# Conditioned linear attention, adapter projection and sparse gated feed-forward, in tiles

A Trainium2 kernel in raw Bass, and a series of changes to it. Each change is traced through the code, then its result is given.

The kernel walks over TILES column tiles of 512 rows and pipelines them by one tile: in `step(i)` the front part (conditioning, attention, output projection, adapter) of tile i + 1 runs among the gated feed-forward of tile i. The tensor engine makes every matrix product in eight PSUM banks, two each for `gate_ps`, `up_ps`, `down_ps` and `front_ps`, with most operands split into a high and a low part. The scalar engine makes the high parts, the activations, the magnitudes and the copy `x1_held`; the vector engine makes the low parts, the scans, the two-of-four selection from `mag` through `beats` into `sparse`, and the sum `y`. The sync queue loads `xrow`, `bdiag` and `xcol` and stores `y`. Each engine has its own instruction stream, and counting semaphores such as `sparse_made`, `down_made`, `held`, `y_made` and `y_stored` carry all order between streams and between vector instructions that share a buffer.

## The inputs

The reference program's inputs, by name, type and shape:

~~~text
x: float32 [128, 32, 256]
itok_B_1_198: int32 [128]
itok_B_0_6: int32 [128]
L0_cond_weights: float32 [200, 32, 32]
L0_attn_W_qkv: float32 [768, 256]
L0_attn_W_out: float32 [256, 256]
L0_cond2_W: float32 [256, 256]
L0_cond2_A: float32 [8, 16, 256]
L0_cond2_Bm: float32 [8, 256, 16]
L0_cond2_scalings: float32 [8]
L0_ffn_w_gate: float32 [256, 1024]
L0_ffn_w_up: float32 [256, 1024]
L0_ffn_w_down: float32 [1024, 256]
~~~

## The kernel

This version passes the check below.

~~~python
from contextlib import ExitStack
import concourse.bass as bass
from concourse import mybir
F32 = mybir.dt.float32
F32R = mybir.dt.float32r
BF16 = mybir.dt.bfloat16
I32 = mybir.dt.int32
U32 = mybir.dt.uint32
ALU = mybir.AluOpType
ACT = mybir.ActivationFunctionType
P = 128
ATTN_EPS = 1e-09
def adaln_attn_ffn(
    nc: bass.Bass,
    x_rows: bass.AP,
    x_cols: bass.AP,
    cond_idx: bass.AP,
    adapter_idx: bass.AP,
    cond_w: bass.AP,
    w_qkv: bass.AP,
    w_out: bass.AP,
    w_ada: bass.AP,
    lora_a: bass.AP,
    lora_b: bass.AP,
    lora_scale: bass.AP,
    lora_id: bass.AP,
    w_gate: bass.AP,
    w_up: bass.AP,
    w_down: bass.AP,
    y_cols: bass.AP,
):
    ROWS, T = x_rows.shape
    B = cond_idx.shape[0]
    C = ROWS // B
    NT = 512
    TILES = ROWS // NT
    KH = T // P
    GRP = NT // P
    BPG = P // C
    BPT = NT // C
    MEMB = w_gate.shape[1]
    QB = w_gate.shape[2] // P
    NB = QB * MEMB
    HEAD_SCALE = 16 ** -0.5
    assert KH == 2 and MEMB == 4 and QB == 2 and lora_b.shape[0] == P and B == P
    FRONT = ["cond0", "cond1", "q0", "k0", "q1", "k1", "v0", "v1", "out0", "out1", "xa", "ada0", "ada1"]
    BANK = {"cond0": 0, "cond1": 1, "q0": 0, "k0": 1, "q1": 0, "k1": 1, "v0": 0, "v1": 1,
            "out0": 0, "out1": 1, "xa": 0, "ada0": 1, "ada1": 0}
    FREED = ["cond0", "cond1", "v0", "v1", "out0", "out1", "xa", "ada0", "ada1"]
    NF, NV = len(FRONT), len(FREED)
    def made(t, name):
        return NF * t + FRONT.index(name) + 1
    def freed(t, name):
        return NV * t + FREED.index(name) + 1
    ctx = ExitStack()
    with ctx:
        def sb(name, shape, dt=F32):
            return ctx.enter_context(nc.sbuf_tensor(name, shape, dt))
        def bank(name):
            return ctx.enter_context(nc.psum_tensor(name, [P, NT], F32))
        def sem(name):
            return ctx.enter_context(nc.semaphore(name))
        qkv_hi, qkv_lo = (sb(f"qkv_{s}", [P, KH, 3 * T], F32R) for s in ("hi", "lo"))
        wo_hi, wo_lo = (sb(f"wo_{s}", [P, KH, T], F32R) for s in ("hi", "lo"))
        wa_hi, wa_lo = (sb(f"wa_{s}", [P, KH, T], F32R) for s in ("hi", "lo"))
        la_hi, la_lo = (sb(f"la_{s}", [P, KH, P], F32R) for s in ("hi", "lo"))
        lb_hi, lb_lo = (sb(f"lb_{s}", [P, T], F32R) for s in ("hi", "lo"))
        gate_hi, gate_lo = (sb(f"gate_{s}", [P, KH, MEMB, QB * P], F32R) for s in ("hi", "lo"))
        up_hi, up_lo = (sb(f"up_{s}", [P, KH, MEMB, QB * P], F32R) for s in ("hi", "lo"))
        wd = sb("wd", [P, QB, MEMB, T])
        hid = sb("hid", [P, QB, MEMB, NT])
        sparse = sb("sparse", [P, QB, MEMB, NT])
        raw_gate = hid[:, 0].rearrange("p j n -> p (j n)").rearrange("p (h j q) -> p h j q", h=KH, j=MEMB)
        raw_up = hid[:, 1].rearrange("p j n -> p (j n)").rearrange("p (h j q) -> p h j q", h=KH, j=MEMB)
        raw_s = sparse[:, :].rearrange("p m j n -> p (m j n)")
        at = 0
        raws = []
        for n in (KH * 3 * T, KH * T, KH * T, KH * P, T):
            raws.append(raw_s[:, at:at + n])
            at += n
        raw_qkv, raw_wo, raw_wa, raw_la = (r.rearrange("p (h n) -> p h n", h=KH) for r in raws[:4])
        raw_lb = raws[4]
        xrow = sb("xrow", [P, GRP, T])
        bdiag = sb("bdiag", [P, GRP, P])
        xcol = sb("xcol", [P, KH, NT])
        xc_hi, xc_lo = (sb(f"xc_{s}", [P, KH, NT], F32R) for s in ("hi", "lo"))
        expo = sb("expo", [P, 2, NT])
        phi = sb("phi", [P, 4, NT])
        kvs = sb("kvs", [P, KH, NT])
        kcs = sb("kcs", [P, KH, NT])
        x1 = sb("x1", [P, KH, NT])
        x1_hi, x1_lo = (sb(f"x1_{s}", [P, KH, NT], F32R) for s in ("hi", "lo"))
        xa = sb("xa", [P, NT])
        xa_hi, xa_lo = (sb(f"xa_{s}", [P, NT], F32R) for s in ("hi", "lo"))
        h2_hi, h2_lo = (sb(f"h2_{s}", [P, KH, NT], F32R) for s in ("hi", "lo"))
        silu = sb("silu", [P, 2, NT])
        mag = sb("mag", [P, QB, MEMB, NT])
        beats = sb("beats", [P, 2, 2, NT], BF16)
        inner = sb("inner", [P, 2, NT], BF16)
        wins = sb("wins", [P, NT], BF16)
        x1_held = sb("x1_held", [P, KH, NT])
        y = sb("y", [P, KH, NT])
        carry = sb("carry", [P, NT])
        cidx = sb("cidx", [P, 1], I32)
        aidx = sb("aidx", [P, B], I32)
        lscale = sb("lscale", [P, 1])
        lid = sb("lid", [P, 1])
        lmask = sb("lmask", [P, B])
        gathered = hid[:, 0].rearrange("p j n -> p (j n)")[:, 0:C * C]
        w_sel = nc.dram_tensor("w_sel", (B, C * C), F32).ap()
        gate_ps = [bank(f"gate_ps{n}") for n in range(2)]
        up_ps = [bank(f"up_ps{n}") for n in range(2)]
        down_ps = [bank(f"down_ps{n}") for n in range(KH)]
        front_ps = [bank(f"front_ps{n}") for n in range(2)]
        idx_in = sem("idx_in")
        gather_in = sem("gather_in")
        gather_out = sem("gather_out")
        bdiag_zero = sem("bdiag_zero")
        tables_in = sem("tables_in")
        qkv_in, wproj_in, gate_in, up_in, wd_in = (sem(f"{n}_in") for n in ("qkv", "wproj", "gate", "up", "wd"))
        w_hi_ready = sem("w_hi_ready")
        w_ready = sem("w_ready")
        tables_ready = sem("tables_ready")
        mask_ready = sem("mask_ready")
        xrow_in, bdiag_in, xcol_in = sem("xrow_in"), sem("bdiag_in"), sem("xcol_in")
        front_made = sem("front_made")
        front_freed = sem("front_freed")
        phi_parts = sem("phi_parts")
        phi_made = sem("phi_made")
        xc_hi_made, at_hi_made, x1_hi_made, xa_hi_made, h2_hi_made = (
            sem(f"{n}_hi_made") for n in ("xc", "at", "x1", "xa", "h2"))
        attn_step = [sem(f"attn_step{d}") for d in range(KH)]
        at_ready, x1_ready, xa_ready = sem("at_ready"), sem("x1_ready"), sem("xa_ready")
        gu_made = sem("gu_made")
        silu_made = sem("silu_made")
        hid_made = sem("hid_made")
        mag_made = sem("mag_made")
        sel_step = sem("sel_step")
        sparse_made = sem("sparse_made")
        down_made = sem("down_made")
        y_made = sem("y_made")
        y_stored = sem("y_stored")
        held = sem("held")
        SPLITS = [
            (raw_qkv[:, 0], qkv_hi[:, 0], qkv_lo[:, 0], qkv_in, 16),
            (raw_qkv[:, 1], qkv_hi[:, 1], qkv_lo[:, 1], qkv_in, 16),
            (raw_wo, wo_hi, wo_lo, wproj_in, 64),
            (raw_wa, wa_hi, wa_lo, wproj_in, 64),
            (raw_la, la_hi, la_lo, wproj_in, 64),
            (raw_lb, lb_hi, lb_lo, wproj_in, 64),
            (raw_gate[:, 0], gate_hi[:, 0], gate_lo[:, 0], gate_in, 16),
            (raw_gate[:, 1], gate_hi[:, 1], gate_lo[:, 1], gate_in, 16),
            (raw_up[:, 0], up_hi[:, 0], up_lo[:, 0], up_in, 16),
            (raw_up[:, 1], up_hi[:, 1], up_lo[:, 1], up_in, 16),
        ]
        QKV_SPLIT, PROJ_SPLIT, ALL_SPLIT = 2, 6, len(SPLITS)
        block = ctx.enter_context(nc.Block())
        @block.sync
        def _(sp):
            xrow_v = x_rows.rearrange("(n g p) t -> n p g t", g=GRP, p=P)
            xcol_v = x_cols.rearrange("(h p) (n r) -> n p h r", p=P, r=NT)
            wsel_v = w_sel.rearrange("(n g j) (c d) -> n j c g d", g=GRP, j=BPG, c=C)
            y_v = y_cols.rearrange("(h p) (n r) -> n p h r", p=P, r=NT)
            def load_front(t):
                if not (isinstance(t, int) and t == 0):
                    sp.wait_ge(front_made, made(t - 1, "cond1"))
                sp.dma_start(xrow[:], xrow_v[t]).then_inc(xrow_in, 16)
                for j in range(BPG):
                    sp.dma_start(bdiag[C * j:C * (j + 1), :, C * j:C * (j + 1)], wsel_v[t, j]).then_inc(bdiag_in, 16)
            def load_xcol(t, stored=None):
                if not (isinstance(t, int) and t == 0):
                    taken = freed(t - 1, "out1")
                    if stored is not None:
                        taken, stored = sp.snap(taken), sp.snap(16 * stored)
                        sp.wait_ge(y_stored, stored)
                    sp.wait_ge(front_freed, taken)
                sp.dma_start(xcol[:], xcol_v[t]).then_inc(xcol_in, 16)
            def store(i):
                sp.wait_ge(y_made, KH * (i + 1))
                sp.dma_start(y_v[i], y[:]).then_inc(y_stored, 16)
            sp.dma_start(cidx[:], cond_idx).then_inc(idx_in, 16)
            sp.dma_start(xrow[:], xrow_v[0]).then_inc(xrow_in, 16)
            sp.dma_start(raw_qkv, w_qkv.rearrange("(h p) n -> p h n", p=P)).then_inc(qkv_in, 16)
            sp.wait_ge(gather_in, 16)
            sp.dma_start(w_sel, gathered).then_inc(gather_out, 16)
            sp.wait_ge(gather_out, 16)
            sp.wait_ge(bdiag_zero, 1)
            for j in range(BPG):
                sp.dma_start(bdiag[C * j:C * (j + 1), :, C * j:C * (j + 1)], wsel_v[0, j]).then_inc(bdiag_in, 16)
            load_xcol(0)
            sp.dma_start(raw_gate, w_gate.rearrange("(h p) j q -> p h j q", p=P)).then_inc(gate_in, 16)
            sp.dma_start(raw_up, w_up.rearrange("(h p) j q -> p h j q", p=P)).then_inc(up_in, 16)
            sp.dma_start(wd[:], w_down.rearrange("(m p) (j n) -> p m j n", p=P, j=MEMB)).then_inc(wd_in, 16)
            load_front(1)
            load_xcol(1)
            with sp.Fori(1, TILES - 1) as i:
                load_front(i + 1)
                store(i - 1)
                load_xcol(i + 1, stored=i)
            store(TILES - 2)
            store(TILES - 1)
            sp.wait_ge(y_stored, 16 * TILES)
        @block.gpsimd
        def _(pool):
            nc.gpsimd.memset(bdiag[:], 0.0).then_inc(bdiag_zero, 1)
            pool.wait_ge(idx_in, 16)
            nc.gpsimd.indirect_dma_start(
                out=gathered, out_offset=None, in_=cond_w,
                in_offset=bass.IndirectOffsetOnAxis(ap=cidx[:, 0:1].bitcast(U32), axis=0)).then_inc(gather_in, 16)
            nc.gpsimd.memset(carry[:], 1.0).then_inc(tables_ready, 1)
            pool.wait_ge(tables_ready, 1)
            nc.gpsimd.memset(carry[:].rearrange("p (b l) -> p b l", l=C)[:, :, 0:1], 0.0).then_inc(tables_ready, 1)
        @block.tensor
        def _(pe):
            def split_product(ps, terms, start=True, stop=True):
                for n, (w_hi, w_lo, v_hi, v_lo) in enumerate(terms):
                    nc.tensor.matmul(ps, w_hi, v_lo, start=start and n == 0, stop=False)
                    nc.tensor.matmul(ps, w_lo, v_hi, start=False, stop=False)
                    last = nc.tensor.matmul(ps, w_hi, v_hi, start=False, stop=stop and n == len(terms) - 1)
                return last
            def cond(t):
                pe.wait_ge(xrow_in, 16 * (t + 1))
                pe.wait_ge(bdiag_in, 16 * BPG * (t + 1))
                if not (isinstance(t, int) and t == 0):
                    pe.wait_ge(front_freed, freed(t - 1, "ada1"))
                for h in range(KH):
                    for g in range(GRP):
                        last = nc.tensor.matmul(front_ps[h][:, P * g:P * (g + 1)], xrow[:, g, P * h:P * (h + 1)],
                                                bdiag[:, g, :], start=True, stop=True)
                    last.then_inc(front_made, 1)
            def project(part, d):
                col = T * part + P * d
                bnk = BANK["qkv"[part] + str(d)]
                split_product(front_ps[bnk][:], [
                    (qkv_hi[:, k, col:col + P], qkv_lo[:, k, col:col + P], xc_hi[:, k], xc_lo[:, k])
                    for k in range(KH)]).then_inc(front_made, 1)
            def qk(t):
                pe.wait_ge(front_freed, freed(t, "cond1"))
                project(0, 0)
                project(1, 0)
                pe.wait_ge(phi_parts, 4 * t + 1)
                project(0, 1)
                pe.wait_ge(phi_parts, 4 * t + 2)
                project(1, 1)
            def v(t):
                pe.wait_ge(phi_parts, 4 * t + 3)
                project(2, 0)
                pe.wait_ge(phi_parts, 4 * t + 4)
                project(2, 1)
            def out_proj(t):
                pe.wait_ge(at_ready, KH * (t + 1))
                for h in range(KH):
                    split_product(front_ps[BANK[f"out{h}"]][:], [
                        (wo_hi[:, k, P * h:P * (h + 1)], wo_lo[:, k, P * h:P * (h + 1)], xc_hi[:, k], xc_lo[:, k])
                        for k in range(KH)]).then_inc(front_made, 1)
            def lora_in(t):
                pe.wait_ge(x1_ready, KH * (t + 1))
                split_product(front_ps[BANK["xa"]][:], [
                    (la_hi[:, k], la_lo[:, k], x1_hi[:, k], x1_lo[:, k]) for k in range(KH)]).then_inc(front_made, 1)
            def adapted(t):
                for h in range(KH):
                    cols = slice(P * h, P * (h + 1))
                    ps = front_ps[BANK[f"ada{h}"]][:]
                    if h:
                        pe.wait_ge(xa_ready, t + 1)
                    split_product(ps, [(wa_hi[:, k, cols], wa_lo[:, k, cols], x1_hi[:, k], x1_lo[:, k])
                                       for k in range(KH)], stop=False)
                    if not h:
                        pe.wait_ge(xa_ready, t + 1)
                    split_product(ps, [(lb_hi[:, cols], lb_lo[:, cols], xa_hi[:], xa_lo[:])],
                                  start=False).then_inc(front_made, 1)
            def gate_up(i, b, first=False):
                m, j = divmod(b, MEMB)
                cols = slice(P * m, P * (m + 1))
                if not (first and b < 2):
                    pe.wait_ge(silu_made, NB * i + b - 1)
                split_product(gate_ps[b % 2][:], [
                    (gate_hi[:, k, j, cols], gate_lo[:, k, j, cols], h2_hi[:, k], h2_lo[:, k])
                    for k in range(KH)]).then_inc(gu_made, 1)
                if not (first and b < 2):
                    pe.wait_ge(hid_made, NB * i + b - 1)
                split_product(up_ps[b % 2][:], [
                    (up_hi[:, k, j, cols], up_lo[:, k, j, cols], h2_hi[:, k], h2_lo[:, k])
                    for k in range(KH)]).then_inc(gu_made, 1)
            def down(i, m):
                if m == 0:
                    pe.wait_ge(held, i + 1)
                for j in range(MEMB):
                    pe.wait_ge(sparse_made, NB * i + MEMB * m + j + 1)
                    for h in range(KH):
                        last = nc.tensor.matmul(down_ps[h][:], wd[:, m, j, P * h:P * (h + 1)], sparse[:, m, j],
                                                start=(m == 0 and j == 0), stop=(m == QB - 1 and j == MEMB - 1))
                    last.then_inc(down_made, 1)
            def step(i, first=False, last=False):
                if not last:
                    cond(i + 1)
                if not first:
                    down(i - 1, 0)
                pe.wait_ge(front_freed, freed(i, "ada1"))
                gate_up(i, 0, first)
                if not last:
                    qk(i + 1)
                gate_up(i, 1, first)
                if not last:
                    v(i + 1)
                if not first:
                    down(i - 1, 1)
                for b in (2, 3, 4, 5):
                    gate_up(i, b, first)
                if not last:
                    out_proj(i + 1)
                gate_up(i, 6, first)
                if not last:
                    lora_in(i + 1)
                gate_up(i, 7, first)
                if not last:
                    adapted(i + 1)
            cond(0)
            pe.wait_ge(w_ready, QKV_SPLIT)
            qk(0)
            v(0)
            pe.wait_ge(w_ready, PROJ_SPLIT)
            out_proj(0)
            lora_in(0)
            adapted(0)
            pe.wait_ge(w_ready, ALL_SPLIT)
            step(0, first=True)
            pe.wait_ge(wd_in, 16)
            with pe.Fori(1, TILES - 1) as i:
                step(i)
            step(TILES - 1, last=True)
            down(TILES - 1, 0)
            down(TILES - 1, 1)
        @block.scalar
        def _(act):
            def split_weight(n):
                raw, hi, _, arrived, count = SPLITS[n]
                act.wait_ge(arrived, count)
                nc.scalar.copy(hi[:] if len(hi.shape) < 3 else hi[:, :], raw).then_inc(w_hi_ready, 1)
            def cond_hi(t):
                for h in range(KH):
                    act.wait_ge(front_made, made(t, f"cond{h}"))
                    nc.scalar.copy(xc_hi[:, h], front_ps[h][:]).then_inc(xc_hi_made, 1)
            def phi_terms(t, s):
                ps = front_ps[s % 2][:]
                act.wait_ge(front_made, made(t, FRONT[2 + s]))
                if s >= 2:
                    act.wait_ge(phi_made, 4 * t + s - 1)
                elif not (isinstance(t, int) and t == 0):
                    act.wait_ge(phi_made, 4 * t + s - 1)
                nc.scalar.activation(expo[:, s % 2], ps, ACT.Exp)
                if s == 0 and not (isinstance(t, int) and t == 0):
                    act.wait_ge(at_ready, KH * t)
                nc.scalar.activation(phi[:, s], ps, ACT.Relu).then_inc(phi_parts, 1)
            def attn_hi(t, d):
                act.wait_ge(attn_step[d], 7 * (t + 1))
                act.wait_ge(front_made, made(t, "v1"))
                nc.scalar.copy(xc_hi[:, d], kvs[:, d]).then_inc(at_hi_made, 1)
            def x1_hi_part(t, h):
                act.wait_ge(front_freed, freed(t, f"out{h}"))
                nc.scalar.copy(x1_hi[:, h], x1[:, h]).then_inc(x1_hi_made, 1)
            def xa_hi_part(t):
                act.wait_ge(front_freed, freed(t, "xa"))
                nc.scalar.copy(xa_hi[:], xa[:]).then_inc(xa_hi_made, 1)
            def h2_hi_part(t, h):
                act.wait_ge(front_made, made(t, f"ada{h}"))
                nc.scalar.copy(h2_hi[:, h], front_ps[BANK[f"ada{h}"]][:]).then_inc(h2_hi_made, 1)
            def silu_gate(i, b, first=False):
                act.wait_ge(gu_made, 2 * (NB * i + b) + 1)
                if not (first and b < 2):
                    act.wait_ge(hid_made, NB * i + b - 1)
                nc.scalar.activation(silu[:, b % 2], gate_ps[b % 2][:], ACT.Silu).then_inc(silu_made, 1)
            def magnitude(i, b):
                m, j = divmod(b, MEMB)
                act.wait_ge(hid_made, NB * i + b + 1)
                nc.scalar.activation(mag[:, m, j], hid[:, m, j], ACT.Abs).then_inc(mag_made, 1)
            def hold_x1(i):
                act.wait_ge(y_made, KH * i)
                nc.scalar.copy(x1_held[:], x1[:]).then_inc(held, 1)
            def step(i, first=False, last=False):
                t = i + 1
                if not last:
                    cond_hi(t)
                silu_gate(i, 0, first)
                magnitude(i, 0)
                if not last:
                    for s in range(4):
                        phi_terms(t, s)
                silu_gate(i, 1, first)
                magnitude(i, 1)
                hold_x1(i)
                silu_gate(i, 2, first)
                magnitude(i, 2)
                if not last:
                    attn_hi(t, 0)
                silu_gate(i, 3, first)
                magnitude(i, 3)
                silu_gate(i, 4, first)
                magnitude(i, 4)
                if not last:
                    attn_hi(t, 1)
                silu_gate(i, 5, first)
                magnitude(i, 5)
                if not last:
                    x1_hi_part(t, 0)
                    x1_hi_part(t, 1)
                silu_gate(i, 6, first)
                magnitude(i, 6)
                if not last:
                    xa_hi_part(t)
                silu_gate(i, 7, first)
                magnitude(i, 7)
                if not last:
                    h2_hi_part(t, 0)
                    h2_hi_part(t, 1)
            act.dma_start(raw_wo, w_out.rearrange("(h p) n -> p h n", p=P)).then_inc(wproj_in, 16)
            act.dma_start(raw_wa, w_ada.rearrange("(h p) n -> p h n", p=P)).then_inc(wproj_in, 16)
            act.dma_start(raw_la, lora_a.rearrange("(h p) n -> p h n", p=P)).then_inc(wproj_in, 16)
            act.dma_start(raw_lb, lora_b).then_inc(wproj_in, 16)
            act.dma_start(aidx[:], adapter_idx.to_broadcast([P, B])).then_inc(tables_in, 16)
            act.dma_start(lscale[:], lora_scale).then_inc(tables_in, 16)
            act.dma_start(lid[:], lora_id).then_inc(tables_in, 16)
            for n in range(PROJ_SPLIT):
                split_weight(n)
            cond_hi(0)
            for s in range(4):
                phi_terms(0, s)
            for n in range(PROJ_SPLIT, ALL_SPLIT):
                split_weight(n)
            attn_hi(0, 0)
            attn_hi(0, 1)
            x1_hi_part(0, 0)
            x1_hi_part(0, 1)
            xa_hi_part(0)
            h2_hi_part(0, 0)
            h2_hi_part(0, 1)
            step(0, first=True)
            with act.Fori(1, TILES - 1) as i:
                step(i)
            step(TILES - 1, last=True)
        @block.vector
        def _(dve):
            def f32(ap):
                return ap.bitcast(F32)
            def split_weight(n):
                raw, hi, lo, _, _ = SPLITS[n]
                dve.wait_ge(w_hi_ready, n + 1)
                nc.vector.tensor_tensor(lo[:, :], raw, f32(hi[:, :]), ALU.subtract).then_inc(w_ready, 1)
            def cond_lo(t):
                for h in range(KH):
                    dve.wait_ge(xc_hi_made, KH * t + h + 1)
                    nc.vector.tensor_tensor(xc_lo[:, h], front_ps[h][:], f32(xc_hi[:, h]),
                                            ALU.subtract).then_inc(front_freed, 1)
            def phi_sum(t, s):
                dve.wait_ge(phi_parts, 4 * t + s + 1)
                nc.vector.scalar_tensor_tensor(phi[:, s], expo[:, s % 2], 1.0, phi[:, s],
                                               ALU.min, ALU.add).then_inc(phi_made, 1)
            def kv_scan(t, d):
                dve.wait_ge(phi_made, 4 * t + 2 * d + 2)
                nc.vector.tensor_tensor_scan(kcs[:, d], carry[:], phi[:, 2 * d + 1], 0.0,
                                             ALU.mult, ALU.add).then_inc(attn_step[d], 1)
                dve.wait_ge(front_made, made(t, f"v{d}"))
                nc.vector.tensor_tensor(kvs[:, d], phi[:, 2 * d + 1], front_ps[d][:],
                                        ALU.mult).then_inc(front_freed, 1)
                dve.wait_ge(front_freed, freed(t, f"v{d}"))
                nc.vector.tensor_tensor_scan(kvs[:, d], carry[:], kvs[:, d], 0.0,
                                             ALU.mult, ALU.add).then_inc(attn_step[d], 1)
            def ratio_terms(t, d):
                dve.wait_ge(attn_step[d], 7 * t + 1)
                nc.vector.tensor_tensor(kcs[:, d], phi[:, 2 * d], kcs[:, d], ALU.mult).then_inc(attn_step[d], 1)
                dve.wait_ge(attn_step[d], 7 * t + 2)
                nc.vector.tensor_tensor(kvs[:, d], phi[:, 2 * d], kvs[:, d], ALU.mult).then_inc(attn_step[d], 1)
                dve.wait_ge(attn_step[d], 7 * t + 3)
                nc.vector.tensor_scalar(kcs[:, d], kcs[:, d], ATTN_EPS, None, ALU.add).then_inc(attn_step[d], 1)
            def invert(t, d):
                dve.wait_ge(attn_step[d], 7 * t + 5)
                nc.vector.reciprocal(kcs[:, d], kcs[:, d]).then_inc(attn_step[d], 1)
            def ratio(t, d):
                dve.wait_ge(attn_step[d], 7 * t + 6)
                nc.vector.tensor_tensor(kvs[:, d], kvs[:, d], kcs[:, d], ALU.mult).then_inc(attn_step[d], 1)
            def attn_lo(t, d):
                dve.wait_ge(at_hi_made, KH * t + d + 1)
                nc.vector.tensor_tensor(xc_lo[:, d], kvs[:, d], f32(xc_hi[:, d]), ALU.subtract).then_inc(at_ready, 1)
            def residual(t, h):
                dve.wait_ge(xcol_in, 16 * (t + 1))
                dve.wait_ge(front_made, made(t, f"out{h}"))
                if not (isinstance(t, int) and t == 0):
                    dve.wait_ge(held, t)
                nc.vector.scalar_tensor_tensor(x1[:, h], front_ps[BANK[f"out{h}"]][:], HEAD_SCALE, xcol[:, h],
                                               ALU.mult, ALU.add).then_inc(front_freed, 1)
            def x1_lo_part(t, h):
                dve.wait_ge(x1_hi_made, KH * t + h + 1)
                nc.vector.tensor_tensor(x1_lo[:, h], x1[:, h], f32(x1_hi[:, h]), ALU.subtract).then_inc(x1_ready, 1)
            def mask_lora(t):
                dve.wait_ge(front_made, made(t, "xa"))
                own = lmask[:, bass.ds(t * BPT, BPT)].unsqueeze(2).to_broadcast([P, BPT, C])
                nc.vector.tensor_tensor(xa[:].rearrange("p (b l) -> p b l", l=C),
                                        front_ps[BANK["xa"]][:].rearrange("p (b l) -> p b l", l=C),
                                        own, ALU.mult).then_inc(front_freed, 1)
            def xa_lo_part(t):
                dve.wait_ge(xa_hi_made, t + 1)
                nc.vector.tensor_tensor(xa_lo[:], xa[:], f32(xa_hi[:]), ALU.subtract).then_inc(xa_ready, 1)
            def h2_lo_part(t, h):
                dve.wait_ge(h2_hi_made, KH * t + h + 1)
                nc.vector.tensor_tensor(h2_lo[:, h], front_ps[BANK[f"ada{h}"]][:], f32(h2_hi[:, h]),
                                        ALU.subtract).then_inc(front_freed, 1)
            def hidden(i, b):
                m, j = divmod(b, MEMB)
                dve.wait_ge(silu_made, NB * i + b + 1)
                dve.wait_ge(gu_made, 2 * (NB * i + b) + 2)
                nc.vector.tensor_tensor(hid[:, m, j], silu[:, b % 2], up_ps[b % 2][:], ALU.mult).then_inc(hid_made, 1)
            SEL = 9
            def select_compare(i, m):
                base = SEL * (QB * i + m)
                dve.wait_ge(mag_made, NB * i + MEMB * (m + 1))
                if not (isinstance(i, int) and i == 0 and m == 0):
                    dve.wait_ge(sparse_made, NB * i + MEMB * m)
                pairs = mag[:, m].rearrange("p (a b) n -> p a b n", b=2)
                nc.vector.tensor_tensor(inner[:], pairs[:, :, 0], pairs[:, :, 1], ALU.is_ge).then_inc(sel_step, 1)
                nc.vector.tensor_tensor(beats[:, 0], mag[:, m, 0:2], mag[:, m, 2:4], ALU.is_ge).then_inc(sel_step, 1)
                nc.vector.tensor_tensor(beats[:, 1, 0], mag[:, m, 0], mag[:, m, 3], ALU.is_ge).then_inc(sel_step, 1)
                nc.vector.tensor_tensor(beats[:, 1, 1], mag[:, m, 1], mag[:, m, 2], ALU.is_ge).then_inc(sel_step, 1)
                return base
            def select_count(i, m):
                base = SEL * (QB * i + m)
                dve.wait_ge(sel_step, base + 1)
                nc.vector.tensor_scalar(inner[:], inner[:], 3.0, None, ALU.mult).then_inc(sel_step, 1)
                dve.wait_ge(sel_step, base + 4)
                nc.vector.tensor_tensor(beats[:, 0], beats[:, 0], beats[:, 1], ALU.add).then_inc(sel_step, 1)
                dve.wait_ge(sel_step, base + 6)
                nc.vector.tensor_tensor(wins[:], beats[:, 0, 0], beats[:, 0, 1], ALU.add).then_inc(sel_step, 1)
            def select_rank(i, m):
                base = SEL * (QB * i + m)
                both = wins[:].unsqueeze(1).to_broadcast([P, 2, NT])
                dve.wait_ge(sel_step, base + 7)
                nc.vector.tensor_tensor(beats[:, 0], both, inner[:], ALU.add).then_inc(sel_step, 1)
                nc.vector.tensor_tensor(beats[:, 1], both, inner[:], ALU.subtract).then_inc(sel_step, 1)
            def select_keep(i, m):
                base = SEL * (QB * i + m)
                dve.wait_ge(sel_step, base + 9)
                for j, (rank, bound, op) in enumerate([
                        (beats[:, 0, 0], 4.0, ALU.is_ge), (beats[:, 1, 0], 1.0, ALU.is_ge),
                        (beats[:, 1, 1], 0.0, ALU.is_le), (beats[:, 0, 1], 3.0, ALU.is_le)]):
                    nc.vector.scalar_tensor_tensor(sparse[:, m, j], rank, bound, hid[:, m, j],
                                                   op, ALU.mult).then_inc(sparse_made, 1)
            def result(i, last=False):
                for h in range(KH):
                    dve.wait_ge(down_made, NB * (i + 1))
                    dve.wait_ge(held, i + 1)
                    if last and not h:
                        dve.wait_ge(y_stored, 16 * i)
                    nc.vector.tensor_tensor(y[:, h], down_ps[h][:], x1_held[:, h], ALU.add).then_inc(y_made, 1)
            def step(i, first=False, last=False):
                t = i + 1
                if not last:
                    cond_lo(t)
                if not first:
                    select_compare(i - 1, 1)
                hidden(i, 0)
                if not first:
                    select_count(i - 1, 1)
                if not last:
                    phi_sum(t, 0)
                    phi_sum(t, 1)
                if not first:
                    select_rank(i - 1, 1)
                if not last:
                    phi_sum(t, 2)
                    phi_sum(t, 3)
                hidden(i, 1)
                if not first:
                    select_keep(i - 1, 1)
                if not last:
                    kv_scan(t, 0)
                    kv_scan(t, 1)
                    ratio_terms(t, 0)
                    invert(t, 0)
                if not first:
                    result(i - 1)
                hidden(i, 2)
                if not last:
                    ratio(t, 0)
                    ratio_terms(t, 1)
                    attn_lo(t, 0)
                hidden(i, 3)
                if not last:
                    invert(t, 1)
                hidden(i, 4)
                if not last:
                    ratio(t, 1)
                select_compare(i, 0)
                hidden(i, 5)
                if not last:
                    attn_lo(t, 1)
                select_count(i, 0)
                if not last:
                    residual(t, 0)
                    residual(t, 1)
                    x1_lo_part(t, 0)
                hidden(i, 6)
                if not last:
                    x1_lo_part(t, 1)
                select_rank(i, 0)
                if not last:
                    mask_lora(t)
                hidden(i, 7)
                if not last:
                    xa_lo_part(t)
                    h2_lo_part(t, 0)
                    h2_lo_part(t, 1)
                select_keep(i, 0)
            dve.wait_ge(tables_in, 48)
            nc.vector.tensor_scalar(lmask[:], aidx[:], lid[:], lscale[:], ALU.is_equal,
                                    ALU.mult).then_inc(mask_ready, 1)
            for n in range(PROJ_SPLIT):
                split_weight(n)
            cond_lo(0)
            for s in range(4):
                phi_sum(0, s)
            dve.wait_ge(tables_ready, 2)
            kv_scan(0, 0)
            kv_scan(0, 1)
            ratio_terms(0, 0)
            invert(0, 0)
            ratio(0, 0)
            ratio_terms(0, 1)
            attn_lo(0, 0)
            invert(0, 1)
            ratio(0, 1)
            attn_lo(0, 1)
            for n in range(PROJ_SPLIT, ALL_SPLIT):
                split_weight(n)
            residual(0, 0)
            residual(0, 1)
            x1_lo_part(0, 0)
            x1_lo_part(0, 1)
            dve.wait_ge(mask_ready, 1)
            mask_lora(0)
            xa_lo_part(0)
            h2_lo_part(0, 0)
            h2_lo_part(0, 1)
            step(0, first=True)
            with dve.Fori(1, TILES - 1) as i:
                step(i)
            step(TILES - 1, last=True)
            select_compare(TILES - 1, 1)
            select_count(TILES - 1, 1)
            select_rank(TILES - 1, 1)
            select_keep(TILES - 1, 1)
            result(TILES - 1, last=True)
def kernel(**inputs):
    import numpy as _np
    import concourse.bacc as _bacc
    from concourse.bass_utils import run_bass_kernel_spmd as _run
    g = {k: _np.asarray(v) for k, v in inputs.items()}
    x = g["x"]
    B, C, T = x.shape
    rows = x.reshape(B * C, T)
    NA, RANK, _ = g["L0_cond2_A"].shape
    S = g["L0_cond_weights"].shape[0]
    GATE = g["L0_ffn_w_gate"].shape
    def members(w):
        return w.reshape(GATE[0], GATE[1] // 4, 4).transpose(0, 2, 1)
    arrays = {
        "x_rows": rows,
        "x_cols": rows.T,
        "cond_idx": g["itok_B_1_198"].reshape(B, 1),
        "adapter_idx": g["itok_B_0_6"].reshape(1, B),
        "cond_w": g["L0_cond_weights"].reshape(S, C * C),
        "w_qkv": g["L0_attn_W_qkv"].T,
        "w_out": g["L0_attn_W_out"].T,
        "w_ada": g["L0_cond2_W"].T,
        "lora_a": g["L0_cond2_A"].reshape(NA * RANK, T).T,
        "lora_b": g["L0_cond2_Bm"].transpose(0, 2, 1).reshape(NA * RANK, T),
        "lora_scale": _np.repeat(g["L0_cond2_scalings"], RANK).reshape(NA * RANK, 1),
        "lora_id": _np.repeat(_np.arange(NA, dtype=_np.float32), RANK).reshape(NA * RANK, 1),
        "w_gate": members(g["L0_ffn_w_gate"]),
        "w_up": members(g["L0_ffn_w_up"]),
        "w_down": g["L0_ffn_w_down"].reshape(GATE[1] // 4, 4 * T),
    }
    nc = _bacc.Bacc("TRN2", target_bir_lowering=False, num_devices=1)
    arrays = {f"in_{k}": _np.ascontiguousarray(v) for k, v in arrays.items()}
    args = [nc.dram_tensor(k, v.shape, mybir.dt.from_np(v.dtype), kind="ExternalInput").ap()
            for k, v in arrays.items()]
    args.append(nc.dram_tensor("out_y", (T, B * C), F32, kind="ExternalOutput").ap())
    adaln_attn_ffn(nc, *args)
    r = _run(nc, [arrays], core_ids=[0])
    return r.results[0]["out_y"].T.reshape(B, C, T)
~~~

## The check

Each version is built for the chip and then run in the instruction-level simulator with its race detector on. The run must end, and the outputs must be finite and agree with the reference within bounds. A version can fail by a data race (a PSUM bank conflict among them), a semaphore race, a deadlock, NaN or inf, wrong values, a read of memory that it has not written, or a refusal by the build. The simulator fills memory that was never written with NaN and refuses most reads of bytes that still belong to an earlier tile.

## Change 1, to the kernel above

~~~diff
--- before.py
+++ after.py
@@ -284,7 +284,7 @@
                     for k in range(KH)]).then_inc(gu_made, 1)
             def down(i, m):
                 if m == 0:
-                    pe.wait_ge(held, i + 1)
+                    pe.wait_ge(y_made, KH * i)
                 for j in range(MEMB):
                     pe.wait_ge(sparse_made, NB * i + MEMB * m + j + 1)
                     for h in range(KH):
~~~

The change makes the tensor engine, before the first matmul of `down(i, 0)`, wait for `y_made` to reach `KH * i` instead of for `held` to reach `i + 1`. Two things are to be checked: whether both banks of `down_ps` have been read by `result(i - 1)` before `down(i, 0)` writes them, and whether `x1_held` holds tile `i` whenever `result(i)` reads it.

`result(i - 1)` adds `down_ps[h][:]` to `x1_held[:, h]` for `h` 0 and 1, and each add carries `.then_inc(y_made, 1)`. No other instruction raises `y_made`, so tiles 0 to i - 1 bring it to exactly 2 * i. The increment fires when the add completes, so `pe.wait_ge(y_made, KH * i)` passes only after both banks have been read. `result(i - 1)` needs `down_made` at 8 * i, which `down(i - 1, 1)` supplies one tensor step before `down(i, 0)`, so the wait closes no circle.

`x1_held` is written by `hold_x1(i)`, which raises `held` to i + 1. `result(i)` keeps its own `dve.wait_ge(held, i + 1)`, and `hold_x1(i + 1)` overwrites the copy only when `y_made` is 2 * (i + 1), after both reads. The source `x1` is safe too: `residual(i + 1, h)` has `dve.wait_ge(held, t)` with t = i + 1. The matmuls of `down` read `wd` and `sparse`, never `x1_held`, so every user of the copy is still ordered by a wait of its own.

Verdict: it passes the check.

Result: the version passed the check.

## Change 2, to the kernel above

~~~diff
--- before.py
+++ after.py
@@ -196,7 +196,7 @@
             with sp.Fori(1, TILES - 1) as i:
                 load_front(i + 1)
                 store(i - 1)
-                load_xcol(i + 1, stored=i)
+                load_xcol(i + 1)
             store(TILES - 2)
             store(TILES - 1)
             sp.wait_ge(y_stored, 16 * TILES)
~~~

The change calls `load_xcol(i + 1)` in the sync loop without `stored=i`, so the sync queue no longer waits on `y_stored` inside that loop. Two things are to be checked: whether each store has finished reading `y` before the next `result` writes it, and whether every increment of `y_stored` is ordered against the next store's increment.

In each trip `store(i - 1)` stands before `load_xcol(i + 1)` on the sync queue, and both copies have 128 partitions outermost on each side, so both use all 16 DMA engines. The Trainium skill's DMA page says that an engine's semaphore increment lands only after every earlier write of that engine. When the load has brought `xcol_in` to 16 * (i + 2), every engine has written out its share of the store, so its reads of `y` are over. `residual(i + 1, 0)` in the vector `step(i)` waits for that count, and `result(i)` comes in `step(i + 1)`. The final call still waits for `y_stored` at 16 * (TILES - 1).

`store(i)` waits for `y_made` at 2 * (i + 1), hence for `result(i)` and for that load. The increments of `store(i - 1)`, earlier writes on the same engines, have then landed. The last store follows the final `result`, whose count is the sum of all earlier stores. `sp.wait_ge(y_stored, 16 * TILES)` needs every increment, so no store's increments pass for another's.

Verdict: it passes the check.

Result: the version passed the check.

## Change 3, to the kernel above

~~~diff
--- before.py
+++ after.py
@@ -547,7 +547,7 @@
                 for h in range(KH):
                     dve.wait_ge(down_made, NB * (i + 1))
                     dve.wait_ge(held, i + 1)
-                    if last and not h:
+                    if not (isinstance(i, int) and i == 0):
                         dve.wait_ge(y_stored, 16 * i)
                     nc.vector.tensor_tensor(y[:, h], down_ps[h][:], x1_held[:, h], ALU.add).then_inc(y_made, 1)
             def step(i, first=False, last=False):
~~~

The change makes every `result(i)` whose `i` is not the Python integer 0 wait for `y_stored` to reach `16 * i`, before each of its two writes. Two things are to be checked: whether the sync queue can always complete `store(i - 1)` without progress that the waiting vector engine owes it, and whether the count `16 * i` covers every earlier store that reads `y`.

`store(i - 1)` itself waits for `y_made` at 2 * i, which `result(i - 1)` supplies in the vector `step(i)`; `result(i)` comes one step later. In front of that store the sync queue waits for `made(i, "cond1")`, for `freed(i - 1, "out1")` and, through `stored`, for `store(i - 2)`. The vector engine has consumed `cond1` of tile i in `step(i - 1)` and freed `out1` of tile i - 1 in `step(i - 2)`. The earlier store asks only for an earlier `result`. Everything the sync queue needs therefore lies behind the vector engine when it waits, and no circle closes.

Each store adds 16, so stores 0 to i - 1 sum to 16 * i. `store(i)` cannot add to that early, because it waits for `y_made` at 2 * (i + 1), which takes both writes of `result(i)`. The count thus means that all earlier reads of `y` have ended, for `h` 0 and for `h` 1. In the loop's first trip the argument is an expression of value 0, and a wait for 0 passes at once.

Verdict: it passes the check.

Result: the version passed the check.

## Change 4, on top of change 3

~~~diff
--- before.py
+++ after.py
@@ -167,13 +167,9 @@
                 sp.dma_start(xrow[:], xrow_v[t]).then_inc(xrow_in, 16)
                 for j in range(BPG):
                     sp.dma_start(bdiag[C * j:C * (j + 1), :, C * j:C * (j + 1)], wsel_v[t, j]).then_inc(bdiag_in, 16)
-            def load_xcol(t, stored=None):
+            def load_xcol(t):
                 if not (isinstance(t, int) and t == 0):
-                    taken = freed(t - 1, "out1")
-                    if stored is not None:
-                        taken, stored = sp.snap(taken), sp.snap(16 * stored)
-                        sp.wait_ge(y_stored, stored)
-                    sp.wait_ge(front_freed, taken)
+                    sp.wait_ge(front_freed, freed(t - 1, "out1"))
                 sp.dma_start(xcol[:], xcol_v[t]).then_inc(xcol_in, 16)
             def store(i):
                 sp.wait_ge(y_made, KH * (i + 1))
@@ -196,7 +192,7 @@
             with sp.Fori(1, TILES - 1) as i:
                 load_front(i + 1)
                 store(i - 1)
-                load_xcol(i + 1, stored=i)
+                load_xcol(i + 1)
             store(TILES - 2)
             store(TILES - 1)
             sp.wait_ge(y_stored, 16 * TILES)
@@ -535,15 +531,17 @@
                 dve.wait_ge(sel_step, base + 7)
                 nc.vector.tensor_tensor(beats[:, 0], both, inner[:], ALU.add).then_inc(sel_step, 1)
                 nc.vector.tensor_tensor(beats[:, 1], both, inner[:], ALU.subtract).then_inc(sel_step, 1)
-            def select_keep(i, m):
+            def select_keep(i, m, first=False):
                 base = SEL * (QB * i + m)
+                if not first:
+                    dve.wait_ge(down_made, NB * (i - 1) + MEMB * (m + 1))
                 dve.wait_ge(sel_step, base + 9)
                 for j, (rank, bound, op) in enumerate([
                         (beats[:, 0, 0], 4.0, ALU.is_ge), (beats[:, 1, 0], 1.0, ALU.is_ge),
                         (beats[:, 1, 1], 0.0, ALU.is_le), (beats[:, 0, 1], 3.0, ALU.is_le)]):
                     nc.vector.scalar_tensor_tensor(sparse[:, m, j], rank, bound, hid[:, m, j],
                                                    op, ALU.mult).then_inc(sparse_made, 1)
-            def result(i, last=False):
+            def result(i):
                 for h in range(KH):
                     dve.wait_ge(down_made, NB * (i + 1))
                     dve.wait_ge(held, i + 1)
@@ -608,7 +606,7 @@
                     xa_lo_part(t)
                     h2_lo_part(t, 0)
                     h2_lo_part(t, 1)
-                select_keep(i, 0)
+                select_keep(i, 0, first)
             dve.wait_ge(tables_in, 48)
             nc.vector.tensor_scalar(lmask[:], aidx[:], lid[:], lscale[:], ALU.is_equal,
                                     ALU.mult).then_inc(mask_ready, 1)
@@ -647,7 +645,7 @@
             select_count(TILES - 1, 1)
             select_rank(TILES - 1, 1)
             select_keep(TILES - 1, 1)
-            result(TILES - 1, last=True)
+            result(TILES - 1)
 def kernel(**inputs):
     import numpy as _np
     import concourse.bacc as _bacc
~~~

The change removes the `y_stored` wait from `load_xcol`, drops the unused `last` argument of `result`, and adds a `down_made` wait to `select_keep` except in the first step's call. Two things are to be checked: whether the `y_stored` wait in `result` orders every write of `y` after the preceding store, and whether each `down_made` count in `select_keep` is reachable when waited for.

`result(i)` carries `dve.wait_ge(y_stored, 16 * i)` in front of both writes, except for the integer 0, which has no earlier store. Stores 0 to i - 1 add 16 each, and `store(i)` waits for `y_made` at 2 * (i + 1), which only the waiting `result(i)` can complete. So the count means that every earlier read of `y` has ended, without the sync queue's wait. `load_xcol` still waits for `freed(t - 1, "out1")`, so `xcol` stays guarded.

In `step(i)`, `select_keep(i - 1, 1)` waits for 8 * (i - 2) + 8, the end of `down(i - 2, 1)`. The tensor engine runs that in its `step(i - 1)`, fed by the vector `step(i - 1)`. `select_keep(i, 0, first)` waits for 8 * (i - 1) + 4, the end of `down(i - 1, 0)`, which needs `sparse_made` at 8 * (i - 1) + 4 and `held` at i, both from the previous step. The first trip's former count is 0, and `first` skips step 0. The tail call asks for 8 * (TILES - 1), reached by `down(TILES - 2, 1)` from values already selected. Every count is reachable.

Verdict: it passes the check.

Result: the version passed the check.

## Change 5, on top of change 4

~~~diff
--- before.py
+++ after.py
@@ -280,7 +280,7 @@
                     for k in range(KH)]).then_inc(gu_made, 1)
             def down(i, m):
                 if m == 0:
-                    pe.wait_ge(held, i + 1)
+                    pe.wait_ge(y_made, KH * i)
                 for j in range(MEMB):
                     pe.wait_ge(sparse_made, NB * i + MEMB * m + j + 1)
                     for h in range(KH):
~~~

The change replaces the wait on `held` at the start of `down(i, 0)` with a wait for `y_made` to reach `KH * i`. Two things are to be checked: whether no ordering that another engine's buffers need rests on the tensor engine's wait for `held`, and whether `y_made` at `KH * i` means that `result(i - 1)` has finished reading both banks of `down_ps`.

`held` is raised by `hold_x1(i)`, which copies `x1` into `x1_held`. The buffers around it have their own waits: `residual(i + 1, h)` overwrites `x1` after `dve.wait_ge(held, t)` with t = i + 1, `result(i)` reads the copy after `dve.wait_ge(held, i + 1)`, and `hold_x1` rewrites it after `act.wait_ge(y_made, KH * i)`. The tensor engine touches neither buffer. The reuse of `sparse` is covered by the `down_made` waits that `select_keep` has in the version it starts from, and those count finished matmuls. None of this order passes through the tensor engine's wait for `held`.

Each of the two adds of `result(i - 1)` reads one bank of `down_ps` and raises `y_made` by 1 on completion. Nothing else raises it, so 2 * i requires both adds of every tile up to i - 1. The first matmul of `down(i, 0)` comes after that. The wait is reachable: `result(i - 1)` needs `down_made` at 8 * i, `held` at i and `y_stored` at 16 * (i - 1), all of which come from work in front of `down(i, 0)`.

Verdict: it passes the check.

Result: the version passed the check.

## Change 6, to the kernel above

~~~diff
--- before.py
+++ after.py
@@ -647,7 +647,7 @@
             select_count(TILES - 1, 1)
             select_rank(TILES - 1, 1)
             select_keep(TILES - 1, 1)
-            result(TILES - 1, last=True)
+            result(TILES - 1)
 def kernel(**inputs):
     import numpy as _np
     import concourse.bacc as _bacc
~~~

The change calls the final `result(TILES - 1)` without `last=True`, so that call no longer waits for `y_stored` to reach `16 * (TILES - 1)`. Two things are to be checked: whether `store(TILES - 2)` has finished reading `y` before the final `result` writes it, and whether the increments of `y_stored` by the last two stores are ordered.

`store(TILES - 2)` starts when `y_made` is 2 * (TILES - 1), that is, when `result(TILES - 2)` in the last `step` has finished. The final `result` writes `y[:, 0]` after waits for `down_made` at 8 * TILES and `held` at TILES. That `held` comes from `hold_x1(TILES - 1)`, which waits for the same `y_made` count that starts the store, not for the store's end. The strongest `y_stored` wait behind the vector engine is in the loop's last trip, where `load_xcol(i + 1, stored=i)` waits for 16 * (TILES - 2). That covers stores up to TILES - 3. The only later sync DMA is the last store, which itself waits for this `result`.

So nothing orders the read of `y` by `store(TILES - 2)` before the write at `h` = 0: a data race between DMA and vector engine.

The last two stores can now share `y_stored` in flight, since the last one waits only for `y_made`. The one `y_stored` wait after the loop, for 16 * TILES, needs all increments of both, so it misreads nothing. The unordered write comes before that store is issued.

Verdict: it fails with a data race.

Result: the version failed with a data race.

~~~text
RaceCondition: Single-core race (core 0)
WRITE(y) without proper synchronization with prior op READ(y) that updates y_stored to 112, but this WRITE only waited on y_stored >= 96. The prior op is SDMA packets on HWDGE queue of SP (qSPDynamicHW) engines 0,1,2,3,4,5,6,7,8,9,10,11,12,13,14,15 (#60 on engine 0).
Prior Instruction I-138 :  SP DMACopy wait:S[y_made]>=14 out=[dt.float32@out_y_set+3072:[[4096, 128], [524288, 2], [1, 512]]] in=[dt.float32@y_set:[[1024, 128], [512, 2], [1, 512]]] queue=qSPDynamicHW mode=Copy oob_is_err=True cce_op=AluOpType.bypass single_packet=False ant_dge_precooked=True  update:S[y_stored]+=16
[cut]
~~~

## Change 7, on top of change 4

~~~diff
--- before.py
+++ after.py
@@ -280,7 +280,7 @@
                     for k in range(KH)]).then_inc(gu_made, 1)
             def down(i, m):
                 if m == 0:
-                    pe.wait_ge(held, i + 1)
+                    pe.wait_ge(y_made, KH * i)
                 for j in range(MEMB):
                     pe.wait_ge(sparse_made, NB * i + MEMB * m + j + 1)
                     for h in range(KH):
@@ -509,8 +509,6 @@
             def select_compare(i, m):
                 base = SEL * (QB * i + m)
                 dve.wait_ge(mag_made, NB * i + MEMB * (m + 1))
-                if not (isinstance(i, int) and i == 0 and m == 0):
-                    dve.wait_ge(sparse_made, NB * i + MEMB * m)
                 pairs = mag[:, m].rearrange("p (a b) n -> p a b n", b=2)
                 nc.vector.tensor_tensor(inner[:], pairs[:, :, 0], pairs[:, :, 1], ALU.is_ge).then_inc(sel_step, 1)
                 nc.vector.tensor_tensor(beats[:, 0], mag[:, m, 0:2], mag[:, m, 2:4], ALU.is_ge).then_inc(sel_step, 1)
~~~

The change makes `down(i, 0)` wait on `y_made` at `KH * i` instead of on `held`, and removes the `sparse_made` wait from `select_compare`. Two things are to be checked: whether `select_compare` writes `beats` only after the preceding `select_keep` has read it, and whether `down(i, 0)` writes `down_ps` only after `result(i - 1)` has read both banks.

The vector `step(i - 1)` ends with `select_keep(i - 1, 0)`, four instructions that read `beats`. `step(i)` opens with `cond_lo(i + 1)`, then `select_compare(i - 1, 1)`, whose second instruction writes `beats[:, 0]`. `cond_lo` waits on `xc_hi_made`; that leads back through `cond_hi` and `cond(i + 1)` to `freed(i, "ada1")`, raised by `h2_lo_part(i, 1)`, the instruction just before `select_keep`. `mag_made` at 8 * i leads back to `hidden(i - 1, 7)`, which is earlier still. The `down_made` waits of the version it starts from stand inside `select_keep`, after the compare of the same group. No wait reaches the `sparse_made` increments of the four readers, and place in the vector queue is not completion.

The write of `beats` is therefore unordered against those reads, first in the loop's first trip: a data race.

At the other place, each add of `result(i - 1)` reads one bank and raises `y_made` by 1, so 2 * i means that both banks were read before `down(i, 0)`. That exchange is harmless; the removed `sparse_made` wait decides.

Verdict: it fails with a data race.

Result: the version failed with a data race.

~~~text
RaceCondition: Single-core race (core 0)
WRITE(beats) without proper synchronization with prior op READ(beats) which is DVE instruction #93, but this WRITE is only synchronized with DVE instructions through #92.
Prior Instruction I-1478 : DVE TensorScalarPtr wait:S[sel_step]>=9 out=[dt.float32@sparse_set:[[4096, 128], [1, 512]]] in=[dt.bfloat16@beats_set:[[2048, 128], [1, 512]], 4, dt.float32@hid_set:[[4096, 128], [1, 512]]] op0=AluOpType.is_ge reverse0=False op1=AluOpType.mult reverse1=False apply_transpose=False is_tensor_scalar_addr=False is_scalar_tensor_tensor=True is_tensor_tensor_scan=False negate_second_output=False  update:S[sparse_made]++1
[cut]
~~~
